# A change to a kernel

A Trainium2 kernel in raw Bass. Each change is traced through the code before it is run; then its result is given, and at the end why.

## The inputs

From the reference program:

~~~python
kernel_name = 'mk_xattn_ffn_d1_seqx_r8_d8a6bd'
~~~

The reference program's inputs, by name, type and shape:

~~~text
x: float32 [4, 512, 128]
ctx_1024: float32 [4, 154, 128]
mask_SxS2_ik0: int32 [512, 154]
L0_xattn_Wq: float32 [128, 128]
L0_xattn_bq: float32 [128]
L0_xattn_Wk: float32 [128, 128]
L0_xattn_bk: float32 [128]
L0_xattn_Wv: float32 [128, 128]
L0_xattn_bv: float32 [128]
L0_xattn_Wo: float32 [128, 128]
L0_xattn_bo: float32 [128]
L0_ffn_Wg: float32 [128, 16]
L0_ffn_W1: float32 [16, 128, 256]
L0_ffn_b1: float32 [16, 256]
L0_ffn_W11: float32 [16, 128, 256]
L0_ffn_b11: float32 [16, 256]
L0_ffn_W2: float32 [16, 256, 128]
L0_ffn_b2: float32 [16, 128]
L0_ffn_Ws1: float32 [128, 512]
L0_ffn_bs1: float32 [512]
L0_ffn_Ws11: float32 [128, 512]
L0_ffn_bs11: float32 [512]
L0_ffn_Ws2: float32 [512, 128]
L0_ffn_bs2: float32 [128]
~~~

## The kernel

This version passes the check below. Parts that the changes do not touch are left out, as marked.

~~~python
from contextlib import ExitStack
import concourse.bass as bass
from concourse import mybir
ALU = mybir.AluOpType
ACT = mybir.ActivationFunctionType
AX = mybir.AxisListType
F32 = mybir.dt.float32
F32R = mybir.dt.float32r
BF16 = mybir.dt.bfloat16
I32 = mybir.dt.int32
U32 = mybir.dt.uint32
P = 128
B, S, D = 4, 512, 128
NH, DK = 16, 8
SK = 154
SKP = 160
NG, HG = 4, 4
NE, H = 16, 256
NX = 18
NT = B * S // P
QT = S // P
TOK = B * S
EPS = 1e-5
MASKED = -float(2 ** 100)
BIG = 1e30
TILES = 2 * TOK // P + NE
# ... lines 27 to 29 left out
FILL = 8
XW = D + 2
NB = 3 * NE
C_ID = 0
C_MQ = 128
C_MK = 129
C_SELM = 130
C_SELO = 134
C_EPS = 138
C_DESC = 139
C_UP = 155
C_T128 = 283
C_TILE = C_T128 + NE
C_SPARE = C_TILE + TILES
C_DEST = C_SPARE + TILES
C_QUAD = C_DEST + 2 * NT
C_PART = C_QUAD + HG
C_WHO = C_PART + 3
C_ROW = C_WHO + 1
C_FIRST = C_ROW + 1
C_LAST = C_FIRST + 1
C_END = C_LAST + 32
V_BQ, V_BK, V_B1, V_B11 = 0, 4, 8, 12
V_END = 16
CW = SKP + P
# ... lines 55 to 62 left out
        self.eng, self.sem, self.base, self.i, self.per, self.k = eng, sem, 0, 0, 0, 0
# ... lines 64 to 72 left out
def reach(eng, sem, i, per, k):
    if isinstance(i, int) and i * per + k <= 0:
        return
    eng.wait_ge(sem, i * per + k)
# ... lines 77 to 82 left out
def build(nc, x, ctx_t, wq, wk, wv, wo, mask_q, mask_k, bias_cols, bv_rows, bo_rows, bs_rows, wg,
          b_rows, w_shared, w_up, w_down, consts, out):
    stack = ExitStack()
    with stack:
        def sb(name, shape, dt=F32):
            return stack.enter_context(nc.sbuf_tensor(name, shape, dt))
        def sem(name):
            return stack.enter_context(nc.semaphore(name))
        slot_dram = nc.dram_tensor("slot_rows", (SLOTS, XW), F32, kind="Internal").ap()
        result_dram = nc.dram_tensor("result_rows", (SLOTS + 2 * TOK, D), F32, kind="Internal").ap()
        cst = sb("cst", [P, C_END])
        vec = sb("vec", [P, V_END])
        xs = sb("xs", [P, NT, D])
        x_hi, x_lo = sb("x_hi", [P, TOK], F32R), sb("x_lo", [P, TOK], F32R)
        bn, mv = sb("bn", [P, NT, 6]), sb("mv", [P, NT, 2])
        std, rstd, nmr = sb("std", [P, NT]), sb("rstd", [P, NT]), sb("nmr", [P, NT])
        xr = [sb(f"xr{k}", [P, NT, XW]) for k in range(2)]
# ... lines 100 to 102 left out
        cum, nb, thr = (sb(n, [P, B + 1, NE]) for n in ("cum", "nb", "thr"))
        end, delta, q_new, q_jump = (sb(n, [P, B, NE]) for n in ("end", "delta", "q_new", "q_jump"))
        q_last, q_step = sb("q_last", [P, B + 1, NE]), sb("q_step", [P, NE])
        rank, piece = sb("rank", [P, QT, NE]), sb("piece", [P, QT, NE])
        scr, past = sb("scr", [P, NE, NE]), sb("past", [P, B, NE])
        te_part, te_one, te_col = sb("te_part", [P, B]), sb("te_one", [P, B + 1]), sb("te_col", [P, 1])
        slot_f, slot = sb("slot_f", [P, 2, NT]), sb("slot", [P, 2, NT], U32)
        on_t = sb("on_t", [P, S])
        xn_b = on_t[:, :].rearrange("p (q d) -> p q d", q=QT)
        zero = sb("zero", [P, FILL * XW])
        bsr = sb("bsr", [NB, D])
        wg_s, wg_hl = sb("wg_s", [P, NE]), sb("wg_hl", [P, 2 * NE], F32R)
        w_raw = sb("w_raw", [P, 2, WE])
        up_b, one_b = sb("up_b", [P, P], BF16), sb("one_b", [P, P], BF16)
        w = sb("w", [P, 2, 2, 2 * H], F32R)
        wd = sb("wd", [P, NE, 2 * D])
        wr = sb("wr", [P, NE, WU])
        b_raw = sb("b_raw", [NB, D])
        b_part, b_sel = (sb(n, [NB, D], BF16) for n in ("b_part", "b_sel"))
        b_all = sb("b_all", [P, D], BF16)
        attention = ExitStack()
# ... lines 124 to 129 stand in the diff
        wq_hi, wq_lo = sa("wq_hi", [P, NG * P], F32R), sa("wq_lo", [P, NG * P], F32R)
        wk_hi, wk_lo = sa("wk_hi", [P, NG * P], F32R), sa("wk_lo", [P, NG * P], F32R)
        wv_hi, wv_lo = sa("wv_hi", [P, D], F32R), sa("wv_lo", [P, D], F32R)
# ... lines 133 to 154 stand in the diff
        on = sa("on", [P, QT, D])
        attention.close()
# ... lines 157 to 163 left out
        yo = sb("yo", [P, 4, D])
        xo = sb("xo", [P, NT, 2, D])
# ... lines 166 to 172 stand in the diff
         xn_done, xt_done, xhi_done, xlo_done, ctx_hi_done, ctx_split, k_mm,
         k_part_done, k_stack_done, ks_done, ksl_done, v_mm, v_done, rinv_done, vx_done, vl_done, q_mm,
         q_part_done, qs_done, smax_mm, max_done, mt_mm, qmax_done, st_mm, exp_done, pv_mm, os_done, ot_mm,
# ... lines 176 to 182 stand in the diff
            "k_stack_done ks_done ksl_done v_mm v_done rinv_done vx_done vl_done q_mm q_part_done qs_done smax_mm "
# ... lines 184 to 190 stand in the diff
        ld_r = [sem(f"ld_r{c}") for c in range(B)]
        returned = [sem(f"returned{r}") for r in range(4)]
        ident = cst[:, C_ID:C_ID + P]
        def up_weights(n):
            e = block_of(n)
            return wr[:, e, :] if e < NE else wu[:, rung(n) % RW, :]
# ... lines 197 to 218 stand in the diff
            def load_rows(g):
                if g >= 2:
                    sp.wait_ge(tx_mm, g - 1)
                    sp.wait_ge(meta_done, g - 1)
                sp.dma_start(xg[:, g % 2, :, :], rows[GROUPS[g]]).then_inc(ld_g[g % 2], 16)
            ring = [n for n in range(RUN) if block_of(n) >= NE]
            def load_weights(d):
                n = block_of(ring[d])
                e = sp.value_load(te[0:1, n:n + 1], min_val=0, max_val=NE - 1)
                if d >= RW:
                    sp.wait_ge(eh_done, 2 * (ring[d - RW] + 1))
                sp.dma_start(wu[:, d % RW, :], w_up[bass.ds(e, 1), :, :].rearrange("a p n -> (a p) n")
                             ).then_inc(ld_u[d % RW], 16)
            sp.wait_ge(tile_known, 1)
            for d in range(RW):
                load_weights(d)
            sp.wait_ge(sent, 2 * NT * 16)
# ... lines 236 to 244 left out
            for r in range(4):
                sp.wait_ge(returned[r], (RUN - r + 3) // 4 * 16)
            pairs = result_dram[SLOTS:SLOTS + 2 * TOK, :].rearrange("(p t k) d -> p t k d", t=NT, k=2)
            for c in range(B):
                sp.dma_start(xo[:, QT * c:QT * c + QT, :, :], pairs[:, QT * c:QT * c + QT, :, :]).then_inc(ld_r[c], 16)
            for c in range(B):
                sp.wait_ge(out_done, c + 1)
                sp.dma_start(out[:, QT * c:QT * c + QT, :], xs[:, QT * c:QT * c + QT, :]).then_inc(stored, 16)
            sp.wait_ge(zeroed, 16)
            sp.wait_ge(stored, 16 * B)
        @block.vector
        def _(dve):
            chain = Chain(dve, dve_step)
            link = chain.then
            def statistics(tiles, rows):
# ... lines 260 to 278 stand in the diff
                return xs[:, bass.ds((b + nb) * QT + q, 1), :].rearrange("p a d -> p (a d)")
            def batch_statistics(b, nb):
                reach(dve, x1_done, b, 1, nb + 1)
                statistics(range(QT), (batch_rows(b, nb, q) for q in range(QT))).then_inc(ln_step, 1)
                reach(dve, ln_step, b, 3, 3 * nb + 1)
                for q in range(QT):
# ... lines 285 to 291 stand in the diff
                                         op0=ALU.mult, op1=ALU.mult).then_inc(ln_step, 1)
                reach(dve, ln_step, b, 3, 3 * nb + 3)
                reach(dve, turned_lo, b, 1, nb)
                reach(dve, copied, b, 1, nb)
                for q in range(QT):
                    last = dve.tensor_scalar(xn_b[:, q, :], batch_rows(b, nb, q), rstd[:, q:q + 1], nmr[:, q:q + 1],
                                             ALU.mult, ALU.add)
                last.then_inc(normed, 1)
            def batch_low(b, nb):
                reach(dve, turned_hi, b, 1, nb + 1)
                tok = bass.ds((b + nb) * S, S)
                dve.tensor_tensor(x_lo[:, tok], ps[:, T_, :], x_hi[:, tok].bitcast(F32), ALU.subtract).then_inc(turned_lo, 1)
# ... lines 304 to 308 left out
            def largest(b, of, m, one):
                tiles = slice(QT * b, QT * b + QT)
                link(dve.tensor_reduce(four(m, b), of[:, tiles, :], AX.X, ALU.max))
                link(dve.tensor_tensor(one[:, tiles, :], of[:, tiles, :], four_rows(m, b), ALU.is_equal))
            def first_of_largest(b, one):
                tiles = slice(QT * b, QT * b + QT)
# ... lines 315 to 317 left out
            def read_logits(b):
                tiles = slice(QT * b, QT * b + QT)
# ... lines 320 to 323 left out
            def pick(b, step):
                tiles = slice(QT * b, QT * b + QT)
# ... lines 326 to 339 left out
            def gates(b):
# ... lines 341 to 343 left out
                tiles = slice(QT * b, QT * b + QT)
# ... lines 345 to 348 left out
            def slots(b, step):
                tiles = slice(QT * b, QT * b + QT)
# ... lines 351 to 360 left out
                elif step == 2:
                    link(dve.tensor_tensor(delta[:, b, :], nb[:, b + 1, :], nb[:, b, :], ALU.subtract))
                    dve.tensor_tensor_scan(end[:, b, :], delta[:, b, :], zero[:, 0:NE],
                                           end[:, b - 1, NE - 1:NE] if b else float(NE), ALU.add, ALU.add).then_inc(scanned, 1)
# ... lines 365 to 374 left out
                else:
# ... lines 376 to 378 left out
                    dve.tensor_copy(slot[:, :, tiles], slot_f[:, :, tiles]).then_inc(slots_done, 1)
            def next_blocks(b):
                dve.tensor_scalar(thr[:, b + 1, :], nb[:, b + 1, :], float(P), None, ALU.mult)
                link(dve.scalar_tensor_tensor(out=q_step[:, :], in0=delta[:, b, :], scalar=0.0, in1=q_jump[:, b, :],
                                              op0=ALU.is_gt, op1=ALU.mult))
                link(dve.tensor_tensor(q_last[:, b + 1, :], q_last[:, b, :], q_step[:, :], ALU.add))
            def tile_experts():
                link(dve.tensor_scalar(past[:, :, :], end[:, :, :], cst[:, C_ROW:C_ROW + 1], None, ALU.is_le))
                link(dve.tensor_reduce(te_part[:, :], past[:, :, :], AX.X, ALU.add))
                link(dve.scalar_tensor_tensor(out=te_one[:, 0:B], in0=past[:, :, NE - 1], scalar=-float(NE), in1=te_part[:, :],
                                              op0=ALU.mult, op1=ALU.add))
# ... lines 390 to 442 stand in the diff
                                                in1=bor[:, :].unsqueeze(1).to_broadcast([P, B, D]),
                                                op0=ALU.add, op1=ALU.add)
            def key_stack(b, m):
                reach(dve, k_part_done, b, 4, m + 1)
                reach(dve, ks_done, b, 16, 4 * m - 4)
                dve.scalar_tensor_tensor(out=k_stack[:, m % 2, :], in0=ps[:, Q_, 0:SKP],
                                         scalar=vec[:, V_BK + m % 4:V_BK + m % 4 + 1], in1=k_part[:, m % 2, :].bitcast(F32),
                                         op0=ALU.add, op1=ALU.subtract).then_inc(k_stack_done, 1)
            def q_stack(b, m):
                reach(dve, q_part_done, b, 4, m + 1)
                reach(dve, st_mm, b, 20, 5 * m + 5 - 20)
                dve.scalar_tensor_tensor(out=qs[:, m % 4, :], in0=ps[:, Q_, :],
                                         scalar=vec[:, V_BQ + m % 4:V_BQ + m % 4 + 1], in1=q_part[:, m % 2, :].bitcast(F32),
                                         op0=ALU.add, op1=ALU.subtract).then_inc(qs_done, 1)
            def row_max(b, m, q):
                for a in range(2):
                    reach(dve, smax_mm, b, 32, 8 * m + 2 * q + a + 1)
                    dve.tensor_reduce(mpad[:, m % 2, q, 96 + 2 * a:98 + 2 * a],
                                      ps[:, KS_ + a, 0:2 * SK].rearrange("p (c k) -> p c k", c=2),
                                      AX.X, ALU.max, negate=True).then_inc(max_done, 1)
            def normalize(b, m):
# ... lines 464 to 467 left out
                dve.reciprocal(rinv[:, :, :], o[:, :, :, DK]).then_inc(rinv_done, 1)
# ... lines 469 to 472 left out
            def value_rows(b, nb):
# ... lines 474 to 476 left out
                dve.tensor_tensor(v_all[:, :, :], ps[:, M_, 0:2 * D].rearrange("p (a n) -> p a n", a=2),
                                  bvr[:, :].unsqueeze(1).to_broadcast([P, 2, D]), ALU.add).then_inc(v_done, 1)
            def add_attention(b, nb):
                reach(dve, x1_mm, b, 1, nb + 1)
                tiles = bass.ds((b + nb) * QT, QT)
                dve.tensor_tensor(xs[:, tiles, :], ps[:, T_, :].rearrange("p (q d) -> p q d", q=QT), xs[:, tiles, :],
                                  ALU.add).then_inc(x1_done, 1)
            def bias_step(k):
# ... lines 485 to 494 left out
                else:
                    ins = dve.tensor_tensor(b_raw[:, :], b_raw[:, :], b_part[:, :], ALU.subtract)
                ins.then_inc(b_step, 1)
            def batch(b):
                last = b == B - 1
                for g in range(NG):
# ... lines 501 to 508 stand in the diff
                        gates(b - 2)
                    if g == 1 and b >= 2:
# ... lines 511 to 514 left out
                        key_stack(b, g + 2)
                    if g == 3 and b:
# ... lines 517 to 522 stand in the diff
                        next_blocks(b - 2)
                    if g == 3 and b:
# ... lines 525 to 530 stand in the diff
                        add_attention(b, -1)
                        batch_statistics(b, -1)
# ... lines 533 to 549 left out
                    if b == 0 and g in (1, 2):
                        if g == 1:
                            dve.wait_ge(ld_b, 32)
# ... lines 553 to 575 stand in the diff
            def linear_half(k):
                u = k % 4
# ... lines 578 to 581 left out
                dve.scalar_tensor_tensor(out=f_h[:, k % RF, :], in0=ps[:, AB_ + 2 * (k % 2) + 1, :],
                                         scalar=vec[:, V_B11 + u:V_B11 + u + 1], in1=f_s[:, k % 2, :],
                                         op0=ALU.add, op1=ALU.mult).then_inc(h_done, 1)
            def add_shared(c):
                dve.wait_ge(w2_mm, 2 * c + 2)
                rows = xs[:, QT * c:QT * c + QT, :]
                dve.tensor_tensor(rows, ps[:, SUM_[c % 2], :].rearrange("p (q d) -> p q d", q=QT), rows,
                                  ALU.add).then_inc(x2_done, 1)
# ... lines 590 to 631 left out
            def meta(g):
                dve.wait_ge(ld_g[g % 2], 16 * (g // 2) + 16)
                cols = slice(4 * g, 4 * g + 4)
# ... lines 635 to 638 left out
            def hidden(n):
# ... lines 640 to 642 left out
                for c in range(2):
                    dve.wait_ge(esilu_done, 2 * n + c + 1)
                    cols = slice(P * c, P * c + P)
# ... lines 646 to 669 left out
        def _(pool):
# ... lines 671 to 684 left out
            def values(b, m):
                reach(pool, v_done, b, 1, m // 4 + 1)
                reach(pool, pv_mm, b, 20, 5 * m + 5 - 20)
                cols = slice(32 * (m % 4), 32 * (m % 4) + 32)
                pool.tensor_copy(vx[:, HG * (m % 4):HG * (m % 4) + HG, 0:DK],
                                 v_all[:, 0, cols].rearrange("p (h d) -> p h d", d=DK)).then_inc(vx_done, 1)
                pool.tensor_tensor(vl[:, m % 4, :, 0:DK],
                                   v_all[:, 1, cols].rearrange("p (j d) -> p j d", d=DK),
                                   cst[:, C_QUAD:C_QUAD + HG].unsqueeze(2).to_broadcast([P, HG, DK]),
                                   ALU.mult).then_inc(vl_done, 1)
            def split_weights(e):
                pool.wait_ge(ld_f[e], 16)
                pool.tensor_copy(w[:, e, 0, :], w_raw[:, e, 0:2 * H]).then_inc(w_split, 1)
                pool.wait_ge(w_split, 2 * e + 1)
                pool.tensor_tensor(w[:, e, 1, :], w_raw[:, e, 0:2 * H], w[:, e, 0, :].bitcast(F32), ALU.subtract).then_inc(w_split, 1)
            def send(c, pairs):
                pool.wait_ge(slots_done, c + 1)
                pool.wait_ge(copied, c + 1)
                for i in pairs:
                    t, k = QT * c + i // 2, i % 2
                    pool.indirect_dma_start(out=slot_dram[:, :],
                                            out_offset=bass.IndirectOffsetOnAxis(ap=slot[:, k, t:t + 1], axis=0),
                                            in_=xr[k][:, t, :], in_offset=None).then_inc(sent, 16)
            def batch(b):
                last = b == B - 1
                for g in range(NG):
                    if not last or g + 2 < NG:
                        key_stacks(b, g + 2)
                    if not last or g + 1 < NG:
                        values(b, g + 1)
                    if g == 1 and b < B - 1:
                        context_low(b + 1)
                    if g and b >= 2:
# ... lines 718 to 731 stand in the diff
            send(B - 1, range(2 * QT))
            for n in range(RUN):
                pool.wait_ge(yo_done, n + 1)
                pool.indirect_dma_start(out=result_dram[:, :],
                                        out_offset=bass.IndirectOffsetOnAxis(ap=dest[:, n:n + 1], axis=0),
# ... lines 737 to 747 stand in the diff
            def copy_rows(b, nb):
                for k in range(2):
                    last = act.activation(xr[k][:, bass.ds((b + nb) * QT, QT), 0:D], xn_b[:, :, :], ACT.Copy)
                last.then_inc(copied, 1)
            def gate_exp(b):
                act.wait_ge(ex_in, b + 1)
# ... lines 754 to 769 stand in the diff
                reach(act, k_stack_done, b, 4, m - 1)
                act.activation(k_part[:, m % 2, :], ps[:, Q_, 0:SKP], ACT.Identity, bias=mbk[:, m % 4:m % 4 + 1],
                               scale=cst[:, C_MK:C_MK + 1]).then_inc(k_part_done, 1)
            def q_hi(b, m):
                reach(act, q_mm, b, 4, m + 1)
                reach(act, qs_done, b, 4, m - 1)
                act.activation(q_part[:, m % 2, :], ps[:, Q_, :], ACT.Identity, bias=mbq[:, m % 4:m % 4 + 1],
                               scale=cst[:, C_MQ:C_MQ + 1]).then_inc(q_part_done, 1)
            def q_max_rows(b, m):
                reach(act, mt_mm, b, 4, m + 1)
                act.activation(qs[96:128, m % 4, :], ps[96:128, M_, :], ACT.Copy).then_inc(qmax_done, 1)
            def exponent(b, g, t):
# ... lines 782 to 784 left out
                act.activation(pf[:, n % RP, :], ps[:, ST_ + n % 2, :], ACT.Exp, scale=DK ** -0.5).then_inc(exp_done, 1)
            def context_high(b, nb):
                reach(act, k_mm, b, 4, 4 * nb)
                reach(act, v_mm, b, 1, nb)
                act.activation(c_hi[:, :], ctx_s[:, bass.ds(b + nb, 1), :].rearrange("p a n -> p (a n)"),
                               ACT.Copy).then_inc(ctx_hi_done, 1)
            def outputs(b, g):
                reach(act, pv_mm, b, 20, 5 * g + 5)
                reach(act, ot_mm, b, 4, g)
                act.activation(o_s[:, :], ps[:, O_, :], ACT.Copy).then_inc(os_done, 1)
            def turned_outputs(b, nb):
                reach(act, ont_mm, b, 1, nb + 1)
                reach(act, x1_mm, b, 1, nb)
                act.activation(on_t[:, :], ps[:, T_, :], ACT.Copy).then_inc(ont_done, 1)
            def batch(b):
                last = b == B - 1
                for g in range(NG):
# ... lines 802 to 809 left out
                        outputs(b, g - 1)
                    if g == 1 and b:
# ... lines 812 to 818 stand in the diff
                    if next2:
                        q_hi(b, g + 2)
# ... lines 821 to 826 stand in the diff
                        copy_rows(b, -1)
# ... lines 828 to 838 stand in the diff
            for b in range(B):
                batch(b)
            def silu(k):
# ... lines 842 to 844 left out
                act.activation(f_s[:, k % 2, :], ps[:, AB_ + 2 * (k % 2), :], ACT.Silu,
                               bias=vec[:, V_B1 + u:V_B1 + u + 1]).then_inc(silu_done, 1)
# ... lines 847 to 862 left out
            def x_group(g):
                act.wait_ge(tx_mm, g + 1)
                if g >= 2:
                    act.wait_ge(lin_mm, 4 * (g - 1))
                act.activation(x_t[:, g % 2, :], ps[:, TX_ + g % 2, :], ACT.Copy).then_inc(xgt_done, 1)
            def silu_tile(n):
                act.wait_ge(gate_mm, n + 1)
                for c in range(2):
                    if n >= 2:
                        act.wait_ge(eh_done, 2 * (n - 2) + c + 1)
                    cols = slice(P * c, P * c + P)
                    act.activation(e_s[:, n % 2, cols], ps[:, A_ + n % 2, cols], ACT.Silu,
                                   bias=up_weights(n)[:, 2 * H + c:2 * H + c + 1]).then_inc(esilu_done, 1)
# ... lines 876 to 881 left out
        def _(pe):
            def split_mm(out_ap, w_hi_ap, w_lo_ap, m_hi_ap, m_lo_ap, start=True, stop=True):
                pe.matmul(out_ap, w_hi_ap, m_hi_ap, start=start, stop=False)
                pe.matmul(out_ap, w_hi_ap, m_lo_ap, start=False, stop=False)
# ... lines 886 to 896 stand in the diff
                w = slice(P * (m % 4), P * (m % 4) + P)
# ... lines 898 to 903 stand in the diff
            def values(b, nb):
                reach(pe, qmax_done, b, 4, 4 * nb)
                reach(pe, lg_done, b, 1, nb - 1)
                for a, w in enumerate((slice(0, P), slice(SKP, SKP + P))):
                    last = split_mm(ps[:, M_, D * a:D * a + D], c_hi[:, w], c_lo[:, w], wv_hi[:, :], wv_lo[:, :])
# ... lines 909 to 930 left out
            def scores(b, m, t):
# ... lines 932 to 941 left out
                pe.matmul(o, lhs, qs[:, g, :], start=t == 0, stop=True).then_inc(st_mm, 1)
# ... lines 943 to 956 left out
            def turn_out(b, m):
                reach(pe, os_done, b, 4, m + 1)
                reach(pe, on_done, b, 4, m)
                if m % 4 == 0:
# ... lines 961 to 966 stand in the diff
            def turn_normed(b, nb):
                reach(pe, normed, b, 1, nb + 1)
                if nb:
                    reach(pe, on_done, b, 4, 1)
                for q in range(QT):
                    last = pe.transpose(ps[:, T_, P * q:P * q + P], xn_b[:, q, :], ident)
# ... lines 973 to 1009 left out
            def batch(b):
                last = b == B - 1
                for g in range(NG):
                    next1, next2 = not last or g + 1 < NG, not last or g + 2 < NG
                    scores(b, g, 2)
                    if next2:
                        keys(b, g + 2)
# ... lines 1017 to 1020 left out
                    if g == 3 and not last:
# ... lines 1022 to 1027 stand in the diff
                    if g == 1 and b:
                        project(b, -1)
# ... lines 1030 to 1047 left out
                        weighted(b, g, t)
                    if next2:
# ... lines 1050 to 1071 stand in the diff
            for b in range(B):
                batch(b)
            def first(k):
                reach(pe, silu_done, 0, 0, k - 1)
                reach(pe, h_done, 0, 0, k - 1)
                e, u, tok = k % 4 // 2, k % 2, slice(k // 4 * S, k // 4 * S + S)
                for m, done in ((0, a_mm), (1, b_mm)):
                    cols = slice(H * m + P * u, H * m + P * u + P)
                    split_mm(ps[:, AB_ + 2 * (k % 2) + m, :], w[:, e, 0, cols], w[:, e, 1, cols], x_hi[:, tok],
                             x_lo[:, tok]).then_inc(done, 1)
# ... lines 1082 to 1135 left out
            def up(n):
                g = n // 4
                weights, d = up_weights(n), rung(n)
# ... lines 1139 to 1210 left out
def kernel(x, ctx_1024, mask_SxS2_ik0, L0_xattn_Wq, L0_xattn_bq, L0_xattn_Wk, L0_xattn_bk, L0_xattn_Wv, L0_xattn_bv,
# ... lines 1212 to 1222 left out
    ctx_t = np.zeros((D, B, CW), np.float32)
# ... lines 1224 to 1233 left out
    arrays = {
# ... lines 1235 to 1243 left out
        "bv_rows": np.tile(np.asarray(L0_xattn_bv), (P, 1)),
        "bo_rows": np.tile(np.asarray(L0_xattn_bo), (P, 1)),
# ... lines 1246 to 1261 left out
~~~

## The check

Each version is built for the chip and then run in the instruction-level simulator with its race detector on. The run must end, and the outputs must be finite and agree with the reference within bounds. A version can fail by a data race, a semaphore race, a deadlock, NaN or inf, wrong values, a read of memory that it has not written, or a refusal by the build. The simulator fills memory that was never written with NaN and refuses most reads of bytes that still belong to an earlier tile.

## Change 1, to the kernel above

~~~diff
--- before.py
+++ after.py
@@ -124,6 +124,7 @@
         def sa(name, shape, dt=F32):
             return attention.enter_context(nc.sbuf_tensor(name, shape, dt))
         bor, row_nan = sa("bor", [P, D]), sa("row_nan", [P, QT])
+        row_any, row_inv = sa("row_any", [P, QT]), sa("row_inv", [P, QT])
         wo_s, bvr, ctx_s = sa("wo_s", [P, D]), sa("bvr", [P, D]), sa("ctx_s", [P, B, CW])
         identb = sa("identb", [P, P], BF16)
         mq_b, mk_b = sa("mq_b", [P, QT, SK], BF16), sa("mk_b", [P, S], BF16)
@@ -133,22 +134,17 @@
         mbq, mbk = sa("mbq", [P, NG]), sa("mbk", [P, NG])
         mpad = sa("mpad", [P, 2, QT, P])
         vx, vl = sa("vx", [P, NH, 32]), sa("vl", [P, NG, HG, 32])
+        c_hi, c_lo = sa("c_hi", [P, CW], F32R), sa("c_lo", [P, CW], F32R)
+        k_part, k_stack = sa("k_part", [P, 2, SKP], F32R), sa("k_stack", [P, 2, SKP])
+        ks, ksl = sa("ks", [P, NH, SKP], F32R), sa("ksl", [P, NG, HG, 32], F32R)
+        v_all = sa("v_all", [P, 2, D])
+        q_part, qs = sa("q_part", [P, 2, S], F32R), sa("qs", [P, NG, S], F32R)
         setup = ExitStack()
         def ss(name, shape, dt=F32):
             return setup.enter_context(nc.sbuf_tensor(name, shape, dt))
         wq_raw, wk_raw, wv_raw = ss("wq_raw", [P, NG * P]), ss("wk_raw", [P, NG * P]), ss("wv_raw", [P, D])
         mq_raw, mk_raw = ss("mq_raw", [P, QT, SK], I32), ss("mk_raw", [P, S], I32)
-        key_on = ss("key_on", [P, QT, SK])
-        row_any, row_inv = ss("row_any", [P, QT]), ss("row_inv", [P, QT])
         setup.close()
-        c_hi, c_lo = sa("c_hi", [P, CW], F32R), sa("c_lo", [P, CW], F32R)
-        k_part, k_stack = sa("k_part", [P, 2, SKP], F32R), sa("k_stack", [P, 2, SKP])
-        ks, ksl = sa("ks", [P, NH, SKP], F32R), sa("ksl", [P, NG, HG, 32], F32R)
-        v_all = sa("v_all", [P, 2, D])
-        q_part, qs = sa("q_part", [P, 2, S], F32R), sa("qs", [P, NG, S], F32R)
-        tokens = ExitStack()
-        xn = tokens.enter_context(nc.sbuf_tensor("xn", [P, NT, D], F32))
-        tokens.close()
         pf = sa("pf", [P, RP, S])
         o_s = sa("o_s", [P, S])
         rinv = sa("rinv", [P, QT, HG])
@@ -166,7 +162,6 @@
         f_s, f_h = sb("f_s", [P, 2, S]), sb("f_h", [P, RF, S])
         ps = stack.enter_context(nc.psum_tensor("ps", [P, 8, 512], F32))
         Q_, M_, KS_, ST_, O_, T_ = 0, 1, 2, 4, 6, 7
-        X_ = (0, 4, 5, 6)
         AB_, SUM_ = 2, (0, 6)
         TX_, A_, B_, Y_ = 0, 2, 4, 6
         (ld_x, ld_c, ld_w, ld_m, ld_ctx, ld_b, zeroed, dve_step, cleared, scanned, consts_done, whi_done, ln_var, ln_std, ln_step, normed, turned_mm, turned_hi, turned_lo, lgt_mm,
@@ -176,7 +171,7 @@
          on_done, ont_mm, ont_done, x1_mm, x1_done, w_split, b_step, lg_done, ex_in, ex_done, copied, sel_done,
          rank_mm, rank_read, slots_done, sent, tile_known, te_summed, te_mm, a_mm, b_mm, silu_done, h_done, w2_mm,
          x2_done, tx_mm, xgt_done, meta_done, gate_mm, lin_mm, esilu_done, eh_done,
-         ey_mm, yo_done, out_done, stored, ld_d) = (sem(n) for n in (
+         ey_mm, yo_done, out_done, stored, ld_wk, ld_wq, ld_xr, ld_cr, ld_wr, pool_cleared, bias_done, wlo_done, ld_d) = (sem(n) for n in (
             "ld_x ld_c ld_w ld_m ld_ctx ld_b zeroed dve_step cleared scanned "
             "consts_done whi_done ln_var ln_std ln_step normed turned_mm turned_hi turned_lo lgt_mm "
             "xn_done xt_done xhi_done xlo_done ctx_hi_done ctx_split k_mm k_part_done "
@@ -184,7 +179,7 @@
             "max_done mt_mm qmax_done st_mm exp_done pv_mm os_done ot_mm on_done ont_mm ont_done x1_mm x1_done "
             "w_split b_step lg_done ex_in ex_done copied sel_done rank_mm rank_read slots_done sent tile_known te_summed te_mm a_mm b_mm "
             "silu_done h_done w2_mm x2_done tx_mm xgt_done meta_done "
-            "gate_mm lin_mm esilu_done eh_done ey_mm yo_done out_done stored ld_d").split())
+            "gate_mm lin_mm esilu_done eh_done ey_mm yo_done out_done stored ld_wk ld_wq ld_xr ld_cr ld_wr pool_cleared bias_done wlo_done ld_d").split())
         ld_f = [sem(f"ld_f{par}") for par in range(2)]
         ld_g = [sem(f"ld_g{par}") for par in range(2)]
         ld_u = [sem(f"ld_u{r}") for r in range(RW)]
@@ -197,22 +192,27 @@
         block = stack.enter_context(nc.Block())
         @block.sync
         def _(sp):
-            sp.dma_start(xs[:, :, :], x).then_inc(ld_x, 16)
+            sp.dma_start(xs[:, 0:QT, :], x[:, 0:QT, :]).then_inc(ld_x, 16)
             sp.dma_start(cst[:, :], consts).then_inc(ld_c, 16)
+            sp.dma_start(wk_raw[:, :], wk).then_inc(ld_wk, 16)
+            sp.dma_start(wq_raw[:, :], wq).then_inc(ld_wq, 16)
             sp.dma_start(vec[:, :], bias_cols).then_inc(ld_c, 16)
-            for dst, src in ((wk_raw, wk), (wv_raw, wv), (wq_raw, wq), (bor, bo_rows), (wg_s, wg), (wo_s, wo),
-                             (bvr, bv_rows)):
-                sp.dma_start(dst[:, :], src).then_inc(ld_w, 16)
+            sp.dma_start(ctx_s[:, 0:1, :], ctx_t[:, 0:1, :]).then_inc(ld_ctx, 16)
             sp.dma_start(mq_raw[:, :, :], mask_q).then_inc(ld_m, 16)
             sp.dma_start(mk_raw[:, :], mask_k).then_inc(ld_m, 16)
-            sp.dma_start(ctx_s[:, :, :], ctx_t).then_inc(ld_ctx, 16)
+            for dst, src in ((wv_raw, wv), (bvr, bv_rows), (wg_s, wg)):
+                sp.dma_start(dst[:, :], src).then_inc(ld_w, 16)
+            sp.dma_start(xs[:, QT:NT, :], x[:, QT:NT, :]).then_inc(ld_xr, 16)
+            sp.dma_start(ctx_s[:, 1:B, :], ctx_t[:, 1:B, :]).then_inc(ld_cr, 16)
+            for dst, src in ((bor, bo_rows), (wo_s, wo)):
+                sp.dma_start(dst[:, :], src).then_inc(ld_wr, 16)
             for e in range(2):
                 sp.dma_start(w_raw[:, e, :], w_shared[e, :, :]).then_inc(ld_f[e], 16)
             sp.dma_start(b_raw[:, :], b_rows).then_inc(ld_b, 16)
             sp.dma_start(bsr[:, :], bs_rows).then_inc(ld_b, 16)
             sp.dma_start(wd[:, :, :], w_down.rearrange("e p n -> p e n")).then_inc(ld_d, 16)
             sp.dma_start(wr[:, :, :], w_up.rearrange("e p n -> p e n")).then_inc(ld_d, 16)
-            sp.wait_ge(cleared, 1)
+            sp.wait_ge(pool_cleared, 1)
             sp.dma_start(slot_dram.rearrange("(p a s) n -> p a (s n)", p=P, s=FILL),
                          zero[:, :].unsqueeze(1).to_broadcast([P, TILES // FILL, FILL * XW])).then_inc(zeroed, 16)
             rows = slot_dram.rearrange("(g j p) n -> g p j n", p=P, j=4)
@@ -260,19 +260,23 @@
                 for t, row in zip(tiles, rows):
                     last = dve.bn_stats(bn[:, t, :], row)
                 return last
-            def first_statistics():
-                link(statistics(range(NT), (xs[:, t, :] for t in range(NT))))
-                for t in range(NT):
+            def block_statistics(c):
+                tiles = range(QT * c, QT * c + QT)
+                link(statistics(tiles, (xs[:, t, :] for t in tiles)))
+                for t in tiles:
                     last = dve.bn_aggr(mv[:, t, :], bn[:, t, :])
-                last.then_inc(ln_var, 1)
-            def first_scales():
-                dve.wait_ge(ln_std, 1)
-                link(dve.reciprocal(rstd[:, :], std[:, :]))
-                link(dve.scalar_tensor_tensor(out=nmr[:, :], in0=mv[:, :, 0], scalar=-1.0, in1=rstd[:, :],
+                return last
+            def scales(count, cols):
+                dve.wait_ge(ln_std, count)
+                link(dve.reciprocal(rstd[:, cols], std[:, cols]))
+                link(dve.scalar_tensor_tensor(out=nmr[:, cols], in0=mv[:, cols, 0], scalar=-1.0, in1=rstd[:, cols],
                                               op0=ALU.mult, op1=ALU.mult))
             def norm_block(c):
-                for t in range(QT * c, QT * c + QT):
-                    last = dve.tensor_scalar(xn[:, t, :], xs[:, t, :], rstd[:, t:t + 1], nmr[:, t:t + 1],
+                if c:
+                    dve.wait_ge(xt_done, c)
+                for q in range(QT):
+                    t = QT * c + q
+                    last = dve.tensor_scalar(xn_b[:, q, :], xs[:, t, :], rstd[:, t:t + 1], nmr[:, t:t + 1],
                                              ALU.mult, ALU.add)
                 last.then_inc(xn_done, 1)
             def batch_rows(b, nb, q):
@@ -285,7 +289,7 @@
                     last = dve.bn_aggr(mv[:, q, :], bn[:, q, :])
                 last.then_inc(ln_var, 1)
             def batch_norm(b, nb):
-                reach(dve, ln_std, b, 1, nb + 2)
+                reach(dve, ln_std, b, 1, nb + 3)
                 dve.reciprocal(rstd[:, 0:QT], std[:, 0:QT]).then_inc(ln_step, 1)
                 reach(dve, ln_step, b, 3, 3 * nb + 2)
                 dve.scalar_tensor_tensor(out=nmr[:, 0:QT], in0=mv[:, 0:QT, 0], scalar=-1.0, in1=rstd[:, 0:QT],
@@ -390,53 +394,54 @@
                 dve.tensor_reduce(te_col[:, :], te_one[:, :], AX.X, ALU.add).then_inc(te_summed, 1)
             def low_block(c):
                 dve.wait_ge(xhi_done, c + 1)
-                dve.tensor_tensor(x_lo[:, c * S:(c + 1) * S], ps[:, X_[c], :],
+                dve.tensor_tensor(x_lo[:, c * S:(c + 1) * S], ps[:, T_, :],
                                   x_hi[:, c * S:(c + 1) * S].bitcast(F32), ALU.subtract).then_inc(xlo_done, 1)
             dve.memset(mpad[:, :, :, :], 0.0)
-            dve.memset(vx[:, :, :], 0.0)
-            dve.memset(vl[:, :, :, :], 0.0)
-            dve.memset(one_b[:, :], 1.0)
             for v, first in ((cum, 0), (nb, 1), (thr, P)):
                 dve.memset(v[:, 0, :], float(first))
-            dve.memset(b_all[:, :], 0.0)
-            link(dve.memset(zero[:, :], 0.0))
-            dve.memset(vx[:, :, DK:DK + 1], 1.0)
-            for j in range(HG):
-                last = dve.memset(vl[32 * j:32 * j + 32, :, j, DK:DK + 1], 1.0)
-            last.then_inc(cleared, 1)
             dve.wait_ge(ld_x, 16)
-            first_statistics()
-            weights = ((wk_hi, wk_lo, wk_raw), (wv_hi, wv_lo, wv_raw), (wq_hi, wq_lo, wq_raw),
-                       (wg_hl[:, 0:NE], wg_hl[:, NE:2 * NE], wg_s))
-            dve.wait_ge(whi_done, 1)
-            for hi, lo, raw in weights:
+            block_statistics(0).then_inc(ln_var, 1)
+            for count, (hi, lo, raw) in enumerate(((wk_hi, wk_lo, wk_raw), (wq_hi, wq_lo, wq_raw))):
+                if count:
+                    scales(1, slice(0, QT))
+                    norm_block(0)
+                dve.wait_ge(whi_done, count + 1)
                 dve.tensor_tensor(lo[:, :], raw[:, :], hi[:, :].bitcast(F32), ALU.subtract)
-            first_scales()
-            norm_block(0)
             dve.wait_ge(ld_c, 32)
-            dve.tensor_copy(up_b[:, :], cst[:, C_UP:C_UP + P])
-            dve.tensor_copy(q_last[:, 0, :], cst[:, C_TILE:C_TILE + NE])
-            dve.tensor_copy(te_one[:, B:B + 1], cst[:, C_FIRST:C_FIRST + 1])
-            for k in range(2):
-                dve.tensor_copy(xr[k][:, :, D + 1:D + 2], cst[:, C_DEST + NT * k:C_DEST + NT * k + NT].unsqueeze(2))
+            dve.tensor_scalar(mbk[:, :], vec[:, V_BK:V_BK + NG], cst[:, C_MK:C_MK + 1], None, ALU.mult)
+            dve.tensor_scalar(mbq[:, :], vec[:, V_BQ:V_BQ + NG], cst[:, C_MQ:C_MQ + 1], None,
+                              ALU.mult).then_inc(bias_done, 1)
             dve.tensor_copy(identb[:, :], ident)
-            dve.tensor_scalar(mbq[:, :], vec[:, V_BQ:V_BQ + NG], cst[:, C_MQ:C_MQ + 1], None, ALU.mult)
-            dve.tensor_scalar(mbk[:, :], vec[:, V_BK:V_BK + NG], cst[:, C_MK:C_MK + 1], None, ALU.mult)
             low_block(0)
-            dve.wait_ge(ld_m, 32)
-            link(dve.tensor_scalar(key_on[:, :, :], mq_raw[:, :, :], 0.0, None, ALU.not_equal))
-            link(dve.tensor_reduce(row_any[:, :], key_on[:, :, :], AX.X, ALU.max))
-            link(dve.reciprocal(row_inv[:, :], row_any[:, :]))
-            link(dve.tensor_tensor(row_nan[:, :], row_any[:, :], row_inv[:, :], ALU.mult))
-            link(dve.tensor_scalar(row_nan[:, :], row_nan[:, :], -1.0, None, ALU.add))
-            low = 96 + HG
-            for i in range(2):
-                dve.memset(mpad[:, i, :, low + SK - P:low + SK - P + 1], MASKED)
-                dve.tensor_scalar(mpad[:, i, :, low:low + SK - P], mq_raw[:, :, P:SK], 0.0, MASKED, ALU.is_equal, ALU.mult)
-            for dst, src in ((mq_b[:, :, :], mq_raw[:, :, :]), (mk_b[:, :], mk_raw[:, :])):
-                last = dve.tensor_scalar(dst, src, 0.0, MASKED, ALU.is_equal, ALU.mult)
-            last.then_inc(consts_done, 1)
-            norm_block(1)
+            def masks():
+                dve.wait_ge(ld_m, 32)
+                for dst, src in ((mq_b[:, :, :], mq_raw[:, :, :]), (mk_b[:, :], mk_raw[:, :])):
+                    last = dve.tensor_scalar(dst, src, 0.0, MASKED, ALU.is_equal, ALU.mult)
+                last.then_inc(consts_done, 1)
+                low = 96 + HG
+                for i in range(2):
+                    dve.memset(mpad[:, i, :, low + SK - P:low + SK - P + 1], MASKED)
+                    dve.tensor_scalar(mpad[:, i, :, low:low + SK - P], mq_raw[:, :, P:SK], 0.0, MASKED, ALU.is_equal,
+                                      ALU.mult)
+            def other_lows():
+                dve.wait_ge(whi_done, 4)
+                for hi, lo, raw in ((wv_hi[:, :], wv_lo[:, :], wv_raw[:, :]),
+                                    (wg_hl[:, 0:NE], wg_hl[:, NE:2 * NE], wg_s[:, :])):
+                    last = dve.tensor_tensor(lo, raw, hi.bitcast(F32), ALU.subtract)
+                last.then_inc(wlo_done, 1)
+            def routing_constants():
+                dve.tensor_copy(up_b[:, :], cst[:, C_UP:C_UP + P])
+                dve.tensor_copy(q_last[:, 0, :], cst[:, C_TILE:C_TILE + NE])
+                dve.tensor_copy(te_one[:, B:B + 1], cst[:, C_FIRST:C_FIRST + 1])
+                dve.memset(one_b[:, :], 1.0)
+                for k in range(2):
+                    dve.tensor_copy(xr[k][:, :, D + 1:D + 2], cst[:, C_DEST + NT * k:C_DEST + NT * k + NT].unsqueeze(2))
+            def empty_rows():
+                link(dve.tensor_reduce(row_nan[:, :], mq_b[:, :, :], AX.X, ALU.max))
+                link(dve.tensor_scalar(row_any[:, :], row_nan[:, :], 0.0, None, ALU.is_equal))
+                link(dve.reciprocal(row_inv[:, :], row_any[:, :]))
+                link(dve.tensor_tensor(row_nan[:, :], row_any[:, :], row_inv[:, :], ALU.mult))
+                link(dve.tensor_scalar(row_nan[:, :], row_nan[:, :], -1.0, None, ALU.add))
             def add_bias(q):
                 rows = xs[:, :, :].rearrange("p (b q) d -> p b q d", q=QT)[:, :, q, :]
                 return dve.scalar_tensor_tensor(out=rows, in0=rows, scalar=row_nan[:, q:q + 1],
@@ -501,8 +506,18 @@
                     next1, next2 = not last or g + 1 < NG, not last or g + 2 < NG
                     if g == 3 and b:
                         read_logits(b - 1)
+                    if b == 0 and g:
+                        if g == 1:
+                            scales(2, slice(QT, NT))
+                        norm_block(g)
                     if next1:
                         row_max(b, g + 1, 1)
+                    if b == 0 and g == 0:
+                        dve.wait_ge(ld_xr, 16)
+                        block_statistics(1)
+                    if b == 1 and g == 0:
+                        add_bias(0)
+                        add_bias(1)
                     if g == 3 and b:
                         pick(b - 1, 0)
                     if g == 0 and b >= 2:
@@ -517,6 +532,14 @@
                         pick(b - 1, 1)
                     if next1:
                         row_max(b, g + 1, 2)
+                    if b == 0 and g == 0:
+                        block_statistics(2)
+                    if b == 0 and g == 3:
+                        dve.wait_ge(ld_wr, 32)
+                        empty_rows()
+                    if b == 1 and g == 0:
+                        add_bias(2)
+                        add_bias(3)
                     if g == 0 and b >= 2:
                         slots(b - 2, 0)
                     if g == 1 and b >= 2:
@@ -525,6 +548,12 @@
                         pick(b - 1, 2)
                     if next1:
                         row_max(b, g + 1, 3)
+                    if b == 0 and g == 0:
+                        block_statistics(3).then_inc(ln_var, 1)
+                    if b == 0 and g:
+                        low_block(g)
+                    if b == 0 and g == 3:
+                        routing_constants()
                     if g == 0 and b >= 2:
                         slots(b - 2, 1)
                     if g == 1 and b:
@@ -553,23 +582,17 @@
                             link(dve.tensor_tensor(b_raw[:, :], b_raw[:, :], bsr[:, :], ALU.add))
                         for k in range(5 * g - 5, 5 * g):
                             bias_step(k)
-            norm_block(2)
             key_stack(0, 0)
-            norm_block(3)
+            masks()
+            other_lows()
             q_stack(0, 0)
-            low_block(1)
             row_max(0, 0, 0)
             key_stack(0, 1)
             row_max(0, 0, 1)
-            low_block(2)
             row_max(0, 0, 2)
             q_stack(0, 1)
             row_max(0, 0, 3)
             value_rows(0, 0)
-            low_block(3)
-            for q in range(QT):
-                last = add_bias(q)
-            link(last)
             row_max(0, 1, 0)
             for b in range(B):
                 batch(b)
@@ -718,14 +741,20 @@
                         if g == 1 and b == 2:
                             pool.wait_ge(zeroed, 16)
                         send(b - 2, range(3 * g - 3, min(3 * g, 2 * QT)))
-            split_weights(0)
-            split_weights(1)
-            pool.wait_ge(cleared, 1)
+            pool.memset(vx[:, :, :], 0.0)
+            pool.memset(vl[:, :, :, :], 0.0)
+            pool.memset(zero[:, :], 0.0).then_inc(pool_cleared, 1)
+            pool.wait_ge(pool_cleared, 1)
             pool.wait_ge(ld_c, 32)
+            pool.memset(vx[:, :, DK:DK + 1], 1.0)
+            pool.tensor_copy(vl[:, :, :, DK:DK + 1], cst[:, C_QUAD:C_QUAD + HG].unsqueeze(1).unsqueeze(3).to_broadcast([P, NG, HG, 1])).then_inc(cleared, 1)
             context_low(0)
             key_stacks(0, 0)
             key_stacks(0, 1)
+            pool.wait_ge(cleared, 1)
             values(0, 0)
+            split_weights(0)
+            split_weights(1)
             for b in range(B):
                 batch(b)
             send(B - 2, range(2 * QT))
@@ -737,11 +766,11 @@
                                         in_=yo[:, n % 4, :], in_offset=None).then_inc(returned[n % 4], 16)
         @block.scalar
         def _(act):
-            def std_dev(n):
-                act.activation(std[:, 0:n], mv[:, 0:n, 1], ACT.Sqrt, bias=cst[:, C_EPS:C_EPS + 1]).then_inc(ln_std, 1)
+            def std_dev(cols):
+                act.activation(std[:, cols], mv[:, cols, 1], ACT.Sqrt, bias=cst[:, C_EPS:C_EPS + 1]).then_inc(ln_std, 1)
             def batch_std(b, nb):
-                reach(act, ln_var, b, 1, nb + 2)
-                std_dev(QT)
+                reach(act, ln_var, b, 1, nb + 3)
+                std_dev(slice(0, QT))
             def batch_high(b, nb):
                 reach(act, turned_mm, b, 1, nb + 1)
                 act.activation(x_hi[:, bass.ds((b + nb) * S, S)], ps[:, T_, :], ACT.Copy).then_inc(turned_hi, 1)
@@ -754,16 +783,14 @@
                 act.activation(ex[:, QT * b:QT * b + QT], m2[:, QT * b:QT * b + QT], ACT.Exp).then_inc(ex_done, 1)
             def high_block(c):
                 act.wait_ge(xt_done, c + 1)
-                act.activation(x_hi[:, c * S:(c + 1) * S], ps[:, X_[c], :], ACT.Copy).then_inc(xhi_done, 1)
-            act.wait_ge(ld_w, 112)
-            for hi, raw in ((wk_hi, wk_raw), (wv_hi, wv_raw), (wq_hi, wq_raw), (wg_hl[:, 0:NE], wg_s)):
-                last = act.activation(hi[:, :], raw[:, :], ACT.Copy)
-            last.then_inc(whi_done, 1)
+                act.activation(x_hi[:, c * S:(c + 1) * S], ps[:, T_, :], ACT.Copy).then_inc(xhi_done, 1)
+            act.wait_ge(ld_wk, 16)
+            act.activation(wk_hi[:, :], wk_raw[:, :], ACT.Copy).then_inc(whi_done, 1)
             act.wait_ge(ld_c, 32)
             act.wait_ge(ln_var, 1)
-            std_dev(NT)
-            high_block(0)
-            act.wait_ge(consts_done, 1)
+            std_dev(slice(0, QT))
+            act.wait_ge(ld_wq, 16)
+            act.activation(wq_hi[:, :], wq_raw[:, :], ACT.Copy).then_inc(whi_done, 1)
             act.wait_ge(ld_ctx, 16)
             def k_hi(b, m):
                 reach(act, k_mm, b, 4, m + 1)
@@ -812,7 +839,11 @@
                         turned_outputs(b, -1)
                     exponent(b, g, 2)
                     if g == 1 and not last:
+                        if b == 0:
+                            act.wait_ge(ld_cr, 16)
                         context_high(b, 1)
+                    if b == 0 and g:
+                        high_block(g)
                     exponent(b, g, 3)
                     if g == 2 and b:
                         batch_high(b, -1)
@@ -821,6 +852,9 @@
                     if next1:
                         q_max_rows(b, g + 1)
                     exponent(b, g, 4)
+                    if b == 0 and g == 0:
+                        act.wait_ge(ln_var, 2)
+                        std_dev(slice(QT, NT))
                     if g == 3 and last:
                         gate_exp(b - 1)
                     if g == 2 and b:
@@ -828,11 +862,13 @@
                     if g == 1 and b:
                         batch_std(b, -1)
             context_high(0, 0)
-            high_block(1)
+            act.wait_ge(ld_w, 48)
+            for hi, raw in ((wv_hi[:, :], wv_raw), (wg_hl[:, 0:NE], wg_s)):
+                act.activation(hi, raw[:, :], ACT.Copy).then_inc(whi_done, 1)
+            high_block(0)
+            act.wait_ge(bias_done, 1)
             k_hi(0, 0)
-            high_block(2)
             q_hi(0, 0)
-            high_block(3)
             k_hi(0, 1)
             q_hi(0, 1)
             q_max_rows(0, 0)
@@ -886,11 +922,12 @@
                 return pe.matmul(out_ap, w_lo_ap, m_hi_ap, start=False, stop=stop)
             def turn_block(c):
                 pe.wait_ge(xn_done, c + 1)
+                if c >= 2:
+                    pe.wait_ge(on_done, c - 1)
                 for q in range(QT):
-                    last = pe.transpose(ps[:, X_[c], P * q:P * q + P], xn[:, QT * c + q, :], ident)
+                    last = pe.transpose(ps[:, T_, P * q:P * q + P], xn_b[:, q, :], ident)
                 last.then_inc(xt_done, 1)
             pe.wait_ge(ld_c, 32)
-            turn_block(0)
             def keys(b, m):
                 reach(pe, ctx_split, b, 1, m // 4 + 1)
                 reach(pe, qs_done, b, 4, m)
@@ -898,6 +935,8 @@
                 split_mm(ps[:, Q_, 0:SKP], wk_hi[:, w], wk_lo[:, w], c_hi[:, 0:SKP], c_lo[:, 0:SKP]).then_inc(k_mm, 1)
             def queries(b, m):
                 reach(pe, k_stack_done, b, 4, m + 1)
+                if b == 0 and m >= NG:
+                    pe.wait_ge(xlo_done, m // 4 + 1)
                 tok = bass.ds(b * S + m // 4 * S, S)
                 w = slice(P * (m % 4), P * (m % 4) + P)
                 split_mm(ps[:, Q_, :], wq_hi[:, w], wq_lo[:, w], x_hi[:, tok], x_lo[:, tok]).then_inc(q_mm, 1)
@@ -961,6 +1000,8 @@
                     reach(pe, x1_done, b, 1, m // 4)
                 if m % 4 == 1:
                     reach(pe, turned_lo, b, 1, m // 4)
+                if b == 0 and 0 <= m < QT - 1:
+                    pe.wait_ge(xlo_done, m + 2)
                 for q in range(QT):
                     last = pe.transpose(ps[:, T_, P * q:P * q + P], o_s[:, P * q:P * q + P], ident)
                 last.then_inc(ot_mm, 1)
@@ -1022,6 +1063,8 @@
                         values(b, 1)
                     if g == 1 and b:
                         turn_batch(b, -1)
+                    if b == 0 and g:
+                        turn_block(g)
                     scores(b, g, 3)
                     if next1:
                         score_rows(b, g + 1, 2)
@@ -1050,22 +1093,21 @@
                         score_rows(b, g + 2, 0)
                     if g == 2 and b:
                         logits(b, -1)
+            pe.wait_ge(whi_done, 1)
+            turn_block(0)
+            keys(0, 0)
             pe.wait_ge(xlo_done, 1)
+            queries(0, 0)
             pe.wait_ge(consts_done, 1)
-            keys(0, 0)
-            turn_block(1)
-            turn_block(2)
-            queries(0, 0)
-            turn_block(3)
             score_rows(0, 0, 0)
             keys(0, 1)
             score_rows(0, 0, 1)
             queries(0, 1)
             score_rows(0, 0, 2)
+            pe.wait_ge(wlo_done, 1)
             values(0, 0)
             score_rows(0, 0, 3)
             turn_max(0, 0)
-            pe.wait_ge(xlo_done, B)
             scores(0, 0, 0)
             scores(0, 0, 1)
             score_rows(0, 1, 0)
~~~

### Trace

1. The hunks in order.
- SBUF: `row_any, row_inv` become attention buffers. `c_hi` to `qs` move ahead of `setup`, so `pf` and later names reuse the raw bytes. `key_on` and `xn` go.
- PSUM: `X_` goes, and all four input blocks turn through bank `T_` = 7.
- Semaphores: `ld_wk ld_wq ld_xr ld_cr ld_wr pool_cleared bias_done wlo_done` are new.
- SP: the loads are split and reordered, and the zero fill waits `pool_cleared`.
- Vector: statistics run per block, the first-norm code is rewritten, several memsets go, masks and bias work move into closures, and work is spread over batch 0 and batch 1.
- Pool: it clears `vx`, `vl`, `zero` and writes the ones.
- Scalar: weight highs are split, std and `high_block` move, and a wait on `ld_cr` is added.
- Tensor: `turn_block(g)` runs in batch 0, with new waits.

2. Counts of `ln_var` and `ln_std`. `block_statistics(0).then_inc(ln_var, 1)` makes 1, and block 3 makes 2. `std_dev(slice(0, QT))` gives `ln_std` 1 and the g = 0 call gives 2. The batch waits become `nb + 3`: at b = 1, nb = -1 that is 3, the next increment. The counts agree.

3. Do the raw buffers outlive their reuse by `pf`? They take 2048 + 2048 + 512 + 2464 + 2048 = 9120 bytes per partition. The last readers are `masks()` (the `mpad` lines come after `consts_done`) and `other_lows()`, both on Vector before `row_max(0, 0, 0)`. The first `pf` write is an exponent, which waits on `st_mm`; the scores need `qs_done` and the maxima, incremented by later Vector instructions. Vector is a strict FIFO, as the Trainium skill's TensorE page states, so the late `mpad` reads precede those increments. `empty_rows()` reads `mq_b`, which stays allocated, not `mq_raw`. No overlap is left.

4. Are the values of `empty_rows` the same? An unmasked key gives 0 × MASKED = -0.0, a masked one -2^100. The maximum is zero unless all are masked; `is_equal` with 0.0 gives 1 or 0; reciprocal, product and -1 follow as before. Each step is linked. Equal.

5. Startup order. Tensor waits `whi_done` 1, then `xn_done` 1 in `turn_block(0)`. Vector writes `wk_lo` at count 0, before `norm_block(0)`, so `keys(0, 0)` reads a written `wk_lo`. `wq_lo` precedes `low_block(0)`, whose `xlo_done` is waited before `queries(0, 0)`. `identb` precedes it too. Scalar waits `bias_done` before `k_hi` reads `mbk`. `other_lows` waits `whi_done` 4, which Scalar reaches after `ld_w` 48, so `bvr` is in for `value_rows`. Scalar's `high_block(0)` needs only `turn_block(0)`. No cycle appears.

6. Bank 7 in batch 0. `turn_block(1)` follows the wait on `xlo_done` 1. `turn_out(0, 0)` waits `xlo_done` 2, so `low_block(1)` has read the bank. `turn_block(2)` waits `on_done` 1 and `turn_block(3)` waits 2; `turn_out(0, 2)` waits `xlo_done` 4. The reads and writes alternate under waits.

7. Can those waits deadlock? At g = 1 `norm_block(1)` needs `ln_std` 2, from Scalar's end of g = 0, which needs `ln_var` 2 from Vector's g = 0: all earlier. `low_block(1)` follows `row_max(0, 2, 3)`, which needs `score_rows(0, 2, 3)`. If `turn_out(0, 0)` came before that on Tensor the two would block; both calls lie in left-out lines, so this stays open but unproven.

8. Who orders `add_bias` with its readers? It rewrites `xs` of all four blocks at b = 1, g = 0, after `norm_block(3)` at b = 0. `add_attention(1, -1)` reads `xs` after `x1_mm`; between them `row_max(1, 1, 3)` raises `max_done`, which Tensor must see for the row maxima before `project(1, -1)`. That path also orders `wo_s`, since Vector waited `ld_wr` 32 at b = 0, g = 3, before a later `row_max`.

9. Pool clears. `pool.memset(zero[:, :], 0.0).then_inc(pool_cleared, 1)` is waited before the ones go in, and each core serves the same partitions in both. `cst[:, C_QUAD:...]` broadcast to [P, NG, HG, 1] matches the slice of `vl`, with no PSUM operand. `values` follows `cleared`. Vector's scan over `zero` comes at b = 2 or later, behind `vx_done` and Tensor. Fine.

10. Each removed memset needs a new writer. `vx`, `vl`, `zero`: Pool. `one_b`: `routing_constants()`. `cum`, `nb`, `thr`: kept. `dve.memset(b_all[:, :], 0.0)`: it is deleted, and no added line names `b_all`. The Pool block adds only the three above.

11. Does anything else fill it? `b_all = sb("b_all", [P, D], BF16)` has 128 partitions, while `b_raw`, `b_part`, `b_sel` have NB = 3 × 16 = 48. The bias work runs ten steps (`range(5 * g - 5, 5 * g)` for g = 1, 2) over [NB, D] operands, so it can fill at most rows 0 to 47 from those. Rows 48 to 127 lose their only printed writer. The use of `b_all` and most of `bias_step` are left out; a 128-row buffer cleared whole points to a 128-row contraction, where a zero selector does not hide NaN. If instead every step accumulates into `b_all`, the first one reads unwritten rows as well.

12. Remaining places. `ctx_s[:, 1:B]` is guarded by `ld_cr` before `context_high(0, 1)`. `xs[:, QT:NT]` is guarded by `ld_xr`. The SP fill waits one increment that Pool always makes. The space barely changes, since 9120 raw bytes replace `xn`'s 8192 under `pf`.

13. Weighing. The semaphores and aliases close, apart from the unseen Tensor order of step 7. The lost clear of `b_all` is independent of schedule: its upper rows are never written, and the expert bias product is expected to read them. The forecast is a read of never-written memory, met as NaN in the bias product; the residual chance is that only 48 rows are ever read.

Verdict before the run: it reads memory that it has not written, or goes out of bounds (chance of passing: 22 in 100).

### Result

The version read memory that it had not written, or went out of bounds.

~~~text
RuntimeError: Attempt to read data for sbuf tensor b_all (id: 62) accessed memory that's partially uninitialized
~~~

## Trying a fix

Steps 10 and 11 found this: the message names `b_all`, whose clear was deleted, and "partially uninitialized" fits 128 partitions against the NB = 48 rows of the bias work. The full clear has to return on Vector, ahead of every `bias_step`.

~~~diff
--- before.py
+++ after.py
@@ -398,4 +398,5 @@
                                   x_hi[:, c * S:(c + 1) * S].bitcast(F32), ALU.subtract).then_inc(xlo_done, 1)
             dve.memset(mpad[:, :, :, :], 0.0)
+            dve.memset(b_all[:, :], 0.0)
             for v, first in ((cum, 0), (nb, 1), (thr, P)):
                 dve.memset(v[:, 0, :], float(first))
~~~

The memset again covers all 128 partitions before the batches, and the linked steps of `block_statistics(0)` follow it on Vector, so later writes come after a completed clear. It adds no count and no space. The risk is a second fault that the first hid: step 7's order of `turn_out(0, 0)` is unproven, and the late bias path had not finished running. The run reached a read of `b_all`, which makes an early deadlock less likely. Chance of passing: 83 in 100.

The patched version passed the check.

The run confirms that restoring the clear is enough for the check, and that no second fault that the check reports was hidden behind it; the patched version was not run on a chip. The patch cures the fault: the unwritten rows now hold zero. It takes back one deleted line, so Vector again does that memset at start-up, and the rest of the change stays. No wait is added. The clear need not stand on Vector, as the try says: Pool could do it too, if a wait ordered it before the bias work; that form was not run.

## Why change 1 failed

The rule comes from the message: a read such as this one, of bytes that were never written, is refused, even where only part of the bytes read lacks a writer. Before the change, the full-height memset at the start of Vector's work protected the rows that the bias work likely never reaches. The reading instruction is in left-out lines; likely it is a matmul that contracts all 128 rows.

On a chip those rows would hold leftover SBUF contents. If the other operand is zero there, finite leftovers vanish, but a NaN or inf pattern would spoil the product; that operand is not printed, and a chip is not run.

The trace in hindsight. Steps 10 and 11 decided it, and both hold: the search for a new writer of each removed memset found none for `b_all`, and its height was compared with that of the bias buffers. The reader and most of `bias_step` were left out, so step 11's contraction was a guess; the message settles only that unwritten bytes are read.

Step 7's doubt about a deadlock is settled by the patched version, which differs from the failing one only by the memset and passed.

To carry over. When a change moves or drops a group of start-up memsets, list each cleared buffer and find its new writer, comparing the bytes that are written before each read with the bytes that the read covers. Where the reader is not shown, take the buffer's full height.
